# A change to a kernel

A Trainium2 kernel in Tile. Each change is traced through the code before it is run; then its result is given, and at the end why.

## The inputs

From the reference program:

~~~python
kernel_name = 'mk_decoder_postln_d1_seqx_r4_27f9b8'
~~~

The reference program's inputs, by name, type and shape:

~~~text
x: float32 [2, 1024, 256]
ctx_1024: float32 [2, 77, 256]
L0_attn_Wq: float32 [256, 1024]
L0_attn_Wk: float32 [256, 1024]
L0_attn_Wv: float32 [256, 1024]
L0_attn_Wo: float32 [1024, 256]
L0_attn_bo: float32 [256]
L0_xattn_w_q: float32 [256, 1024]
L0_xattn_w_k: float32 [256, 1024]
L0_xattn_w_v: float32 [256, 1024]
L0_xattn_w_o: float32 [1024, 256]
L0_ffn_w_r: float32 [256, 1]
L0_ffn_b_r: float32 [1]
L0_ffn_W1: float32 [256, 1024]
L0_ffn_b1: float32 [1024]
L0_ffn_W2: float32 [1024, 256]
L0_ffn_b2: float32 [256]
~~~

## The kernel

This version passes the check below. Parts that the changes do not touch are left out, as marked.

~~~python
from contextlib import ExitStack
import concourse.bass as bass
import concourse.tile as tile
from concourse import mybir
from concourse._compat import with_exitstack
from concourse.masks import make_causal_mask, make_identity, make_upper_triangular
F32 = mybir.dt.float32
U32 = mybir.dt.uint32
AF = mybir.ActivationFunctionType
ALU = mybir.AluOpType
AX = mybir.AxisListType
PSUM = bass.MemoryType.PSUM
DRAM = bass.MemoryType.DRAM
P, R32 = 128, 32
B, T, C = 2, 1024, 256
H, D = 16, 64
INNER = H * D
S = 77
FF = 1024
NT = T // P
NC = C // P
NP = INNER // P
NF = FF // P
NB = 512
KEEP = T // 2
SCALE = D**-0.5
EPS = 1e-5
MASKED = -1e30
@with_exitstack
def decoder_layer(
# ... lines 31 to 42 left out
    L0_xattn_w_o,
    L0_ffn_w_r,
    L0_ffn_b_r,
    L0_ffn_W1,
    L0_ffn_b1,
    L0_ffn_W2,
    L0_ffn_b2,
    rope_cos,
    rope_sin,
    out,
):
    nc = tc.nc
    V, A, G, TE = nc.vector, nc.scalar, nc.gpsimd, nc.tensor
    const = ctx.enter_context(tc.tile_pool(name="const", bufs=1))
    xpool = ctx.enter_context(tc.tile_pool(name="x", bufs=2))
    work = ctx.enter_context(tc.tile_pool(name="work", bufs=2))
    small = ctx.enter_context(tc.tile_pool(name="small", bufs=4))
    dram = ctx.enter_context(tc.tile_pool(name="dram", bufs=2, space=DRAM))
    turn = [0]
    def evacuate(dst, src):
        turn[0] ^= 1
        if turn[0]:
            V.tensor_copy(dst, src)
        else:
            A.copy(dst, src)
    ident = const.tile([P, P], F32)
    make_identity(nc, ident)
    causal = const.tile([P, P], F32)
    make_causal_mask(nc, causal, MASKED)
    neg_half = const.tile([P, 1], F32)
    G.memset(neg_half, -0.5)
    ones = const.tile([P, P], F32)
    G.memset(ones, 1.0)
    earlier = const.tile([P, P], F32)
    make_upper_triangular(nc, earlier, diag=False)
    place = const.tile([P, NT], F32)
    G.iota(place, [[P, NT]], 0, 1, allow_small_or_imprecise_dtypes=True)
    def load_wide(w, tag):
        t = wpool.tile([P, NC, INNER], F32, tag=tag, name=f"w_{tag}")
        nc.sync.dma_start(t, w.rearrange("(c p) n -> p c n", p=P))
        return t
    def load_tall(w):
        t = wpool.tile([P, NP, C], F32, tag="tall", name="w_tall")
        nc.sync.dma_start(t, w.rearrange("(c p) n -> p c n", p=P))
        return t
    def transposed_tile(dst, src, i, pool):
        pt = pool.tile([P, NC, P], F32, tag="t", name="pt_x")
        for c in range(NC):
            TE.transpose(pt[:, c, :], src[:, i, c * P : (c + 1) * P], ident)
        evacuate(dst[:, :, i * P : (i + 1) * P], pt)
    def layernorm(dst, y):
        st = small.tile([P, 6], F32, tag="st", name="st")
        V.bn_stats(st, y)
        mv = small.tile([P, 2], F32, tag="mv", name="mv", bufs=8)
        V.bn_aggr(mv, st)
        ve = small.tile([P, 1], F32, tag="ve", name="ve", bufs=8)
        V.tensor_scalar(ve, mv[:, 1:2], EPS, None, ALU.add)
        rs = small.tile([P, 1], F32, tag="rs", name="rs", bufs=8)
        G.tensor_tensor(rs, ve, neg_half, ALU.pow)
        return lambda: V.tensor_scalar(dst, y, mv[:, 0:1], rs, ALU.subtract, ALU.mult)
    def project_tile(attn_t, cols, w, pool, tag):
        po = pool.tile([P, C], F32, tag=tag, name="po_proj")
        for c in range(NP):
            TE.matmul(po, attn_t[:, c, cols], w[:, c, :], start=(c == 0), stop=(c == NP - 1))
        return po
    bo = const.tile([P, C], F32)
    b2 = const.tile([P, C], F32)
    b_r = const.tile([P, 1], F32)
    b1 = const.tile([P, NF], F32)
    w_r = const.tile([P, C], F32)
    cx = const.tile([S, B, C], F32)
    keys = [(b, hp) for b in range(B) for hp in range(NP)]
    groups = [(3, 1, 0), (4, 2), (5,), (6,), (7,)]
    K4 = T // R32
    early = ctx.enter_context(ExitStack())
    e1 = early.enter_context(tc.tile_pool(name="early1", bufs=1, side="right"))
    e2 = early.enter_context(tc.tile_pool(name="early2", bufs=2, side="right"))
    with (
        tc.tile_pool(name="self2", bufs=2) as s2,
        tc.tile_pool(name="self1", bufs=1) as s1,
        tc.tile_pool(name="ps_s", bufs=2, space=PSUM) as ps_s,
        tc.tile_pool(name="ring", bufs=4, space=PSUM) as ring,
    ):
        cx_t = e1.tile([P, NC, B, S], F32, name="cxT")
        cos = e1.tile([P, T], F32, tag="cos", name="cos")
        sin = e1.tile([P, T], F32, tag="sin", name="sin")
        fence = s1.tile([P, T], F32, name="fence")
        G.memset(fence[:, : T - P], 0.0)
        G.tensor_copy(fence[:, T - P :], causal)
        wo = s1.tile([P, NP, C], F32, name="wo")
        p_t = s1.tile([P, (NT + 1) * NT, P], F32, name="pT")
        attn_d = [dram.tile([NP, P, T], F32, tag="attn", name="attn_d") for _ in range(B)]
        x_ts = {}
        xs = [xpool.tile([P, NT, C + 1], F32, tag="x", name="x_0")]
        def load(t, src):
            return lambda: nc.sync.dma_start(t, src)
        def load_next(h):
            if h == 0:
                xs.append(xpool.tile([P, NT, C + 1], F32, tag="x", name="x_1"))
                G.iota(xs[1][:, :, C], [[P, NT]], T, 1, allow_small_or_imprecise_dtypes=True)
            t = slice(h * NT // 2, (h + 1) * NT // 2)
            nc.sync.dma_start(xs[1][:, t, :C], x[1].rearrange("(t p) c -> p t c", p=P)[:, t, :])
        outward = L0_attn_Wo.rearrange("(c p) n -> p c n", p=P)
        later = {
            0: [lambda: load_next(0)],
            1: [lambda: load_next(1)],
            2: [load(bo, L0_attn_bo.partition_broadcast(P))],
            3: [load(b2, L0_ffn_b2.partition_broadcast(P)), load(b_r, L0_ffn_b_r.partition_broadcast(P))],
            4: [
                load(w_r, L0_ffn_w_r.rearrange("c o -> (o c)").partition_broadcast(P)),
                load(b1, L0_ffn_b1.rearrange("(f p) -> p f", p=P)), load(cx, ctx_1024.rearrange("b s c -> s b c")),
            ],
            5: [load(wo[:, : NP // 2, :], outward[:, : NP // 2, :])],
            6: [load(wo[:, NP // 2 :, :], outward[:, NP // 2 :, :])],
        }
        NH = NT // 2
        def turn_x(b, first, last, pool=None):
            for i in range(first, last, 2):
                if i % NH == 0:
                    x_ts[b, i // NH] = e1.tile([P, NC, NB], F32, tag="xT", name=f"xT_{b}", bufs=3)
                pt = ring.tile([P, NC, 2, P], F32, tag="t", name="pt_x")
                for k in range(2):
                    for c in range(NC):
                        TE.transpose(pt[:, c, k, :], xs[b][:, i + k, c * P : (c + 1) * P], ident)
                keep = lambda pt=pt, i=i: A.copy(
                    x_ts[b, i // NH][:, :, i % NH * P : (i % NH + 2) * P], pt.rearrange("p c k q -> p c (k q)")
                )
                if b == 0 and i >= NH:
                    kept_later.append(keep)
                elif b == 0 and i == 0:
                    V.tensor_copy(x_ts[0, 0][:, :, : 2 * P], pt.rearrange("p c k q -> p c (k q)"))
                else:
                    keep()
        kept_later = []
        gate, final = [], []
        after = mybir.DependencyInfo(mybir.DependencyClass.Sync, mybir.DependencyReason.DATA)
        def begin(dst, src):
            ins = nc.sync.dma_start(dst, src)
            if gate:
                tc.add_manual_dep(ins.ins, gate.pop().ins.name, after, reason="the outputs' instructions come first")
        swapped = lambda t: t.rearrange("(h two) i n -> h two (i n)", two=2)
        pieces = [2, 1, 13, 13, 11, 10, 11, 12, 13, 12, 8, 9, 8, 8, 9, 0]
        left = [pieces[0]]
        def split(first, last, most):
            n = 4 if most == 4 and left[0] >= 8 else 2
            if left[0] < n - 1 or last - first < n * P:
                return [slice(first, last)]
            left[0] -= n - 1
            step = -(-(last - first) // n // P) * P
            return [slice(m, min(m + step, last)) for m in range(first, last, step)]
        def fill(n):
            t = ring.tile([P, NB], F32, tag="t", name="unread")
            for _ in range(n):
                TE.matmul(t, ident, ident.unsqueeze(1).to_broadcast([P, NB // P, P]), start=True, stop=True)
        class Pair:
            def __init__(self, n):
                self.n, (self.b, self.hp) = n, keys[n]
                self.pp, self.raw, self.turned, self.p, self.spans = {}, {}, {}, {}, {}
                self.w = self.kq = self.v = self.out = None
            def weights(self):
                if self.w is not None:
                    return
                self.w = e2.tile([P, NC, 3, P], F32, tag="w", name="w_pair")
                cols = slice(self.hp * P, (self.hp + 1) * P)
                for i, w in enumerate((L0_attn_Wk, L0_attn_Wq, L0_attn_Wv)):
                    begin(self.w[:, :, i, :], w.rearrange("(c p) n -> p c n", p=P)[:, :, cols])
            def project(self, of, n):
                if self.kq is None:
                    self.kq = s2.tile([P, 2, T], F32, tag="kq", name="kq")
                pp = self.pp[of, n] = ring.tile([P, NB], F32, tag="t", name="pp_kq")
                for cols in split(0, NB, 4):
                    for c in range(NC):
                        TE.matmul(
                            pp[:, cols], self.w[:, c, "kq".index(of), :], x_ts[self.b, n][:, c, cols],
                            start=(c == 0), stop=(c == NC - 1),
                        )
            def evacuated(self, of, n):
                if n not in self.raw:
                    self.raw[n] = e2.tile([P, 2, NB], F32, tag="raw", name="raw")
                A.copy(self.raw[n][:, "kq".index(of), :], self.pp[of, n])
            def swap(self, n):
                self.turned[n] = e2.tile([P, 2, NB], F32, tag="turned", name="turned")
                src, dst = swapped(self.raw[n]), swapped(self.turned[n])
                for i in range(2):
                    begin(dst[:, i, :], src[:, 1 - i, :])
            def twice(self, table, n):
                return table[:, n * NB : (n + 1) * NB].unsqueeze(1).to_broadcast([P, 2, NB])
            def cosine(self, n, E=G):
                E.tensor_tensor(self.kq[:, :, n * NB : (n + 1) * NB], self.raw[n], self.twice(cos, n), ALU.mult)
            def sine(self, n, E=G):
                E.tensor_tensor(self.turned[n], self.turned[n], self.twice(sin, n), ALU.mult)
            def rotated(self, n, E=G):
                dst = self.kq[:, :, n * NB : (n + 1) * NB]
                E.tensor_tensor(dst, dst, self.turned[n], ALU.add)
            def values(self, n):
                pv = self.pp["v", n] = ring.tile([P, NT // 2, P], F32, tag="t", name="pp_v")
                for i in range(NT // 2):
                    toks = slice(i * P, (i + 1) * P)
                    for c in range(NC):
                        TE.matmul(
                            pv[:, i, :], x_ts[self.b, 2 * n // NT][:, c, toks], self.w[:, c, 2, :],
                            start=(c == 0), stop=(c == NC - 1),
                        )
            def kept(self, n):
                if self.v is None:
                    self.v = e1.tile([P, NT, P], F32, tag="v", name="v")
                    self.v_d = dram.tile([4, R32, NT * P], F32, tag="v", name="v_d")
                A.copy(self.v[:, n : n + NT // 2, :], self.pp["v", n])
            def spread(self):
                begin(self.v_d.rearrange("r k e -> (r k) e"), self.v.rearrange("p n d -> p (n d)"))
            def copies(self):
                self.v4 = s1.tile([P, K4, P], F32, tag="v4", name="v4")
                for r in range(4):
                    (nc.scalar, nc.sync)[r % 2].dma_start(
                        self.v4[r * R32 : (r + 1) * R32, :, :].rearrange("k (c n) d -> k c (n d)", c=4),
                        self.v_d.rearrange("c k e -> k c e"),
                    )
            def scores(self, g):
                if g == 0:
                    self.sums = small.tile([P, 2, NT], F32, tag="sums", name="sums")
                spans, at = [], 0
                self.ps = [ps_s.tile([P, T], F32, tag="s", name="ps_scores") for _ in range(2)]
                for t in groups[g]:
                    end = at + (t + 1) * P
                    spans.append((t, slice(at, end)))
                    m = at
                    while m < end:
                        e = min(m - m % NB + NB, end)
                        for cols in split(m, e, 2):
                            for j in range(2):
                                rows = slice(j * D, (j + 1) * D)
                                TE.matmul(
                                    self.ps[j][:, cols], self.kq[rows, 1, t * P : (t + 1) * P],
                                    self.kq[rows, 0, cols.start - at : cols.stop - at], start=True, stop=True,
                                )
                        m = e
                    at = end
                self.spans[g] = spans
            def least(self, g, j):
                p = self.p[g, j] = s2.tile([P, T], F32, tag="p", name="p", bufs=5)
                neg = self.p[g, j, 0] = small.tile([P, len(groups[g])], F32, tag="neg", name="neg", bufs=6)
                for i, (t, span) in enumerate(self.spans[g]):
                    V.tensor_tensor_reduce(
                        p[:, span], self.ps[j][:, span], fence[:, T - (t + 1) * P :],
                        -SCALE, -MASKED, ALU.add, ALU.min, neg[:, i : i + 1],
                    )
            def exponentials(self, g, j):
                p, neg = self.p[g, j], self.p[g, j, 0]
                for i, (t, span) in enumerate(self.spans[g]):
                    A.activation(
                        p[:, span], p[:, span], AF.Exp, bias=neg[:, i : i + 1], scale=-1.0,
                        accum_out=self.sums[:, j, t : t + 1],
                    )
            def turn(self, g, j):
                for t, span in self.spans[g]:
                    first = (t, NT * (t + 1))[j]
                    step = (NT, 1)[j]
                    V.transpose(
                        p_t[:, first : first + t * step + 1 : step, :],
                        self.p[g, j][:, span].rearrange("p (n k) -> p n k", k=P),
                    )
            def sums_row(self):
                self.pr = ring.tile([2 * NT, P], F32, tag="t", name="pr_sums")
                TE.transpose(self.pr, self.sums.rearrange("p j t -> p (j t)"), ident)
            def inverse(self):
                self.inv = small.tile([2 * NT, P], F32, tag="inv", name="inv", bufs=2)
                V.reciprocal(self.inv, self.pr)
            def flat(self):
                self.inv_d = dram.tile([2, NT * P], F32, tag="inv", name="inv_d")
                begin(self.inv_d.rearrange("j (t q) -> (j t) q", q=P), self.inv)
            def along(self):
                self.over = s1.tile([P, NT, P], F32, tag="over", name="over")
                for j in range(2):
                    begin(
                        self.over[j * D : (j + 1) * D, :, :].rearrange("p t q -> p (t q)"),
                        self.inv_d[j, :].partition_broadcast(D),
                    )
            def output(self, n):
                if n == 0:
                    self.po = [ring.tile([P, NT, R32], F32, tag="t", name="po_self") for _ in range(4)]
                for k in range(4):
                    for j in range(2):
                        first = (NT * n + n, NT * (n + 1) + n)[j]
                        step = (1, NT)[j]
                        last = first + (NT - 1 - n) * step + 1
                        for r in range(k if n == NT - 1 else 0, 4):
                            rows = slice(r * R32, (r + 1) * R32)
                            ins = TE.matmul(
                                self.po[r][j * D : (j + 1) * D, n:, :],
                                self.v4[rows, NT * k + n, j * D : (j + 1) * D],
                                p_t[rows, first:last:step, k * R32 : (k + 1) * R32],
                                start=(n == 0 and k == 0), stop=(n == NT - 1 and k == r),
                            )
                if n in (1, NT - 1) and self.n < len(keys) - 1:
                    gate[:] = [ins]
                elif n == NT - 1:
                    final[:] = [ins]
            def gathered(self, r):
                if self.out is None:
                    self.out = s2.tile([P, NT, P], F32, tag="out", name="out_pair")
                A.copy(self.out[:, :, r * R32 : (r + 1) * R32], self.po[r])
            def gathered_scaled(self, r):
                if self.out is None:
                    self.out = s2.tile([P, NT, P], F32, tag="out", name="out_pair")
                span = slice(r * R32, (r + 1) * R32)
                V.tensor_tensor(self.out[:, :, span], self.po[r], self.over[:, :, span], ALU.mult)
            def scaled(self):
                G.tensor_tensor(self.out, self.out, self.over, ALU.mult)
            def store(self):
                begin(
                    attn_d[self.b][self.hp], self.out.rearrange("p t q -> p (t q)")
                )
        class Closing:
            def __init__(self, b, i):
                self.b, self.i, self.y = b, i, None
            def load(self):
                i, n = self.i, 1
                if self.b == 0:
                    self.n, at = NP, s2.tile([P, NP, P], F32, tag="at", name="attnT")
                else:
                    self.n, n = NP - 2, (2, 0, 2, 0, 1, 1, 2, 0)[i]
                    if n == 0:
                        self.at = closings[1][i - 1].whole[:, :, P:]
                        return
                    if n == 2:
                        at = s2.tile([P, 2, T], F32, tag="kq", name="attnT").rearrange("p i (c t) -> p (i c) t", t=2 * P)
                    else:
                        at = s2.tile([P, NP, P], F32, tag="at", name="attnT")
                self.whole, self.at = at, at[:, :, :P]
                if (self.b, i) == (1, 2):
                    gate[:] = final
                begin(
                    at[:, : self.n, :],
                    attn_d[self.b].rearrange("c p t -> p c t")[:, : self.n, i * P : (i + n) * P],
                )
            def project(self):
                self.xb = work.tile([P, C], F32, tag="xb", name="xb", bufs=6)
                G.tensor_tensor(self.xb, xs[self.b][:, self.i, :C], bo, ALU.add)
                if (self.b, self.i) == (0, NT - 1):
                    self.po = ps_s.tile([P, T], F32, tag="s", name="po_proj")[:, :C]
                else:
                    self.po = ring.tile([P, C], F32, tag="t", name="po_proj")
                for c in range(NP):
                    of = self.at[:, c, :] if c < self.n else pairs[c - NP].out[:, self.i, :]
                    TE.matmul(self.po, of, wo[:, c, :], start=(c == 0), stop=(c == NP - 1))
            def keep(self):
                self.y = work.tile([P, C], F32, tag="y", name="y", bufs=6)
                A.copy(self.y, self.po)
                self.po = self.y
            def norm(self):
                if self.y is None:
                    self.y = work.tile([P, C], F32, tag="y", name="y", bufs=6)
                V.tensor_tensor(self.y, self.po, self.xb, ALU.add)
                self.finish = layernorm(xs[self.b][:, self.i, :C], self.y)
        steps = [
            ("Eq0", 1), ("Ek0", 1), ("Ev4", 1), ("Eq1", 1), ("a0", 0), ("R40", -1), ("S0", 0), ("T00", 0), ("T01", 0),
            ("s1", 0), ("V0", -1), ("a1", 0), ("V1", -1), ("d0", 1), ("B", -2), ("S1", 0), ("V2", -1), ("T10", 0),
            ("V3", -1), ("V4", -1), ("T11", 0), ("S2", 0), ("X00", 0), ("V5", -1), ("R00", 0), ("X01", 0), ("R01", 0),
            ("c0", 1), ("Z", -15), ("X11", 0), ("T20", 0), ("V6", -1), ("T21", 0), ("V7", -1), ("w", 1), ("X10", 0),
            ("X20", 0), ("O1", -1), ("S3", 0), ("R10", 0), ("O0", -1), ("R11", 0), ("Q", -1), ("s0", 1), ("O3", -1),
            ("T31", 0), ("l", 0), ("C", 0), ("O2", -1), ("X31", 0), ("Pk1", 1), ("T30", 0), ("I", -1), ("Pv0", 2),
            ("X30", 0), ("M", -2), ("R20", 0), ("Ek1", 1), ("d1", 1), ("R31", 0), ("Ev0", 2), ("D", -1), ("S4", 0),
            ("R30", 0), ("Pq1", 2), ("L", 3), ("W", -2), ("A", 0), ("c1", 1), ("X21", 0), ("Pq0", 2), ("T41", 0),
            ("Pk0", 2), ("X41", 0), ("T40", 0), ("R21", 0), ("R41", 0), ("X40", 0), ("Pv4", 2),
        ]
        pairs = [Pair(n) for n in range(len(keys))]
        acts = {
            "P": lambda a, x: a.values(int(x[1])) if x[0] == "v" else a.project(x[0], int(x[1])),
            "E": lambda a, x: a.kept(int(x[1])) if x[0] == "v" else a.evacuated(x[0], int(x[1])),
            "d": lambda a, x: a.swap(int(x)),
            "c": lambda a, x: a.cosine(int(x)),
# ... lines 414 to 419 left out
            "T": lambda a, x: a.least(int(x[0]), int(x[1])),
# ... lines 421 to 431 left out
        opening = """
            1L 0Pk0 0Ek0 0Pq0 0Eq0 0H 0h 0Pq1 0c0 0d0 0s0 0a0 0Pk1 0Pv4 0Pv0 0Eq1 0S0 0Ek1 0Ev0 1Pk1 0T00 0d1 0Ev4 0T01
            1Pq1 0X00 0c1 0s1 0X01 1Eq1 1Ek1 1Pv0 0a1 0S1 2L 0R00 0w 0R01 1d1 1Pv4 1c1 1Pq0 1Pk0 0T10 0T11 0S2 1Ev4 0T21
            1Eq0 1Ek0 1d0 0X10 1Ev0 0l 1s1 1w 0X11 2Pq1 0T20 0R10 0S3 0R11 0X21 0X20 0T30 2Pk0 1a1 0T31 0X30 1c0 0S4
            0X31 0R20 1s0 0R30 0R21 1a0 2Eq1 0T40 3L 2Pv4 0T41 2Pv0 0X40 0X41 2Ek0 0R31 0R40 2Pq0 2Ev4 1S0 0R41 1T00
            2Eq0 2Ev0 0V0 1T01 0V1 2d0 0V2 1S1 1T11 0V3 1X00 0V4 0V5 1T10 1S2 1X01 1X11 1R00 0V6 0V7 2w 1X10 0O0 1T20
            1T21 1S3 1R10 1R01 0O1 2c0 1l 1X20 1T31 2Pk1 0O3 1T30 0O2 3Pv4 0Q 2Ek1 1S4 2c1 1X30 2s0 1X21 3Pq1 1R20 3Ev4
            3Pv0 2a0 1R11 3Pk0 0I 1T41 2d1 1R30 1X31 3Pq0 1T40 2S0 1R21 1X41 1X40 1R31 1R40 0D 1R41 2T00 3Ek0 2s1 3Eq1
            4L 2a1 3Eq0 3Ev0 1V0 1V1 3d0 0B 2T01 2X00 1V2 2S1 1V3 1V4 2T10 2T11 1V5 2R00 2S2 2X01 2T20 2T21 1V6 2X11
            2R01 1V7 3c0
        """
        ending = """
            14X10 12M 14X20 14S3 13O0 15s0 14X21 14R11 14R20 14l 13O1 14T31 14T30 14R21 14X30 14X31 15Pk1 15w 13Q 13I
            14S4 15Ek1 14T40 12W 4C 14T41 14X41 13O2 14R10 15a0 15d1 14R31 13O3 14R30 13D 14X40 15c1 14R40 14R41 15S0 4Y
            15T00 14V0 15T01 15X00 14V1 14V2 15X01 15s1 15a1 14V3 5A 13B 15R00 15S1 15T10 14V4 6A 15X10 14V5 15T11 15S2
            14V6 14V7 15X11 15R01 15T21 15l 15T20 13M 14O3 15S3 7A 15X20 5C 15X21 15R10 15T30 14O0 15T31 15R11 15X30
            15R21 14O1 15R30 15X31 13W 15S4 15R20 15T41 15T40 14Q 5U 14O2 15X41 14I 15R31 15X40 6C 15Q 2= 14D 15I 15R40
            6U 15R41 15V0 4Z 14B 5Y 15V1 15V2 0f 15V3 14M 1f 7C 15V4 15V5 5Z 6Y 15V6 6Z 15D 15V7 15B 2f 15O1 15O3 7U 0n
            15O2 15O0 0F 1F 2F 3f 1g 3F 2g 3g 7Y 4f 3z 0N 5f 7Z 4F 5F 1z 6f 6F 4g 0g 7f 2z 5g 5z 4z 6g 7F 7g 1N 6z 7z 0z
        """
        closings = [[Closing(b, i) for i in range(NT)] for b in range(B)]
        closing = {
            "A": (0, Closing.load), "C": (0, Closing.project), "Y": (0, Closing.norm), "Z": (0, lambda a: a.finish()),
            "U": (0, Closing.keep),
            "f": (1, Closing.load), "F": (1, Closing.project), "g": (1, Closing.norm), "z": (1, lambda a: a.finish()),
        }
        done, last = set(), len(keys) - 1
        def do(n, step):
            if (n, step) in done or not 0 <= n < (NT if step in closing else len(keys)):
                return
            if step in closing:
                b, act = closing[step]
                act(closings[b][n])
            elif step == "H":
                turn_x(0, NH, NT)
            elif step == "h":
                for keep in kept_later:
# ... lines 469 to 471 left out
            elif step == "n":
                turn_context()
            else:
                if n == last and step[0] == "O":
                    pairs[n].gathered_scaled(int(step[1]))
# ... lines 477 to 488 left out
        def follow(text):
            for item in text.split():
                step = item.lstrip("0123456789")
                n = int(item[: -len(step)])
                fill(n) if step == "=" else do(n, step)
        half = INNER // 2
        wide, tall = {}, []
        def load_cross(n):
            if n == 0:
                wide["k"] = [e1.tile([P, NC, half], F32, tag="xT", name="w_k2", bufs=3) for _ in range(2)]
                wide["q"] = [e2.tile([P, NC, half], F32, tag="turned", name="w_q2") for _ in range(2)]
                todo = (("k", L0_xattn_w_k), ("q", L0_xattn_w_q))
            else:
                wide["v"] = [e2.tile([P, NC, half], F32, tag="raw", name="w_v2") for _ in range(2)]
                tall.extend(e1.tile([P, NP // 2, C], F32, tag=tag, name="w_o2") for tag in ("cos", "sin"))
# ... lines 504 to 512 left out
        def turn_context():
            pt = ps_s.tile([P, T], F32, tag="s", name="pt_cx")[:, : NC * B * S].rearrange("p (c b s) -> p c b s", c=NC, b=B)
            for b in range(B):
                for c in range(NC):
                    TE.transpose(pt[:, c, b, :], cx[:, b, c * P : (c + 1) * P], ident[:S, :S])
            A.copy(cx_t, pt)
        with tc.manual_schedule():
# ... lines 520 to 531 left out
            for period in range(-8, len(keys)):
                for step, further in steps:
# ... lines 534 to 539 left out
                    elif step == "Z":
                        do(period - NP - 3, "Z")
                    else:
                        do(period + further, step)
                    if (last - 2, "V7") in done:
                        break
                else:
                    continue
                break
            follow(ending)
        x1s = xs
    HS = H * S
    NK = -(-HS // P)
    def pool(name, bufs, **more):
        return ctx.enter_context(tc.tile_pool(name=name, bufs=bufs, reuse_waits="tile", **more))
    c1 = pool("cross1", 1)
    c2 = pool("cross2", 2)
    ps_x = pool("ps_x", 2, space=PSUM)
    ring = pool("ring2", 4, space=PSUM)
    wqk = c1.tile([P, NC, B, H, S], F32, name="wqk")
    packed = [c1.tile([P, NK, C], F32, name=f"packed_{b}") for b in range(B)]
    vo_d = dram.tile([B, HS, C], F32, tag="vo", name="vo_d", bufs=1)
    class Prepare:
        def __init__(self):
            self.held = ExitStack()
            self.pool = self.held.enter_context(tc.tile_pool(name="prepare", bufs=1, reuse_waits="tile"))
        def context(self, of):
            t = self.pool.tile([P, NP, B, S], F32, name=f"{of}T")
            for h2 in range(0, NP, 2):
                pk = ring.tile([P, 2, B, S], F32, tag="t", name=f"pp_{of}2")
                for i in range(2):
                    w, hp = wide[of], h2 + i
                    m = NP // len(w)
                    for c in range(NC):
                        TE.matmul(
                            pk[:, i, :, :].rearrange("p b s -> p (b s)"),
                            w[hp // m][:, c, hp % m * P : (hp % m + 1) * P],
# ... lines 577 to 579 left out
                evacuate(t[:, h2 : h2 + 2, :, :], pk)
            return t
        def turn(self):
            self.wq_t = self.pool.tile([P, NP, C], F32, name="wqT")
            for h2 in range(0, NP, 2):
                pt = ring.tile([P, 2, C], F32, tag="t", name="pt_w")
                w = wide["q"][h2 * 2 // NP]
                for i in range(2):
                    hp = (h2 + i) % (NP // 2)
                    for c in range(NC):
                        TE.transpose(pt[:, i, c * P : (c + 1) * P], w[:, c, hp * P : (hp + 1) * P], ident)
                evacuate(self.wq_t[:, h2 : h2 + 2, :], pt)
        def fold_keys(self, k_t):
            for c in range(NC):
                for h0 in range(0, NP, 3):
                    n = min(3, NP - h0)
                    pa = ps_x.tile([P, 2, NB], F32, tag="sx", name="ps_wqk")
# ... lines 597 to 610 left out
        def fold_values(self, v_t, b, first=0, last=NP, keep=evacuate):
            if first == 0:
                self.vo = self.pool.tile([S, H, C], F32, name=f"vo_{b}")
            vo = self.vo
            heads = vo.rearrange("s (n j) c -> s n j c", j=2)
            for h0 in range(first, last, 2):
                pb = [ring.tile([S, 2, C], F32, tag="t", name="ps_vo") for _ in range(2)]
# ... lines 618 to 633 left out
    HH = H // 2
    Q = HH // 2
    NK2 = KEEP // P
    rows = out.rearrange("b t c -> (b t) c")
    sync = mybir.DependencyInfo(mybir.DependencyClass.Sync, mybir.DependencyReason.DATA)
    def disjoint(ins, group):
        tc.declare_no_dep(ins.ins, group=group, reason="other rows")
        tc.add_to_no_dep_group(group, ins.ins)
        return ins.ins
    class Router:
        def __init__(self, b):
            self.b, self.x2, self.scattered = b, x1s[b], []
            self.route = fp.tile([P, NT], F32, tag="route", name="route")
            self.count = fp.tile([P, NT], F32, tag="count", name="count")
            self.sums = [fp.tile([P, 4 + NT], F32, tag=f"sum{i}", name="sums") for i in range(4)]
            for t in self.sums:
                G.memset(t, 0.0)
            self.every = f1.tile([P, T], F32, tag="every", name="every")
            self.comp = dram.tile([T, C + 1], F32, tag="comp", name="comp")
        def weigh(self, i):
            dead = fp.tile([P, C], F32, tag="dead", name="dead")
            V.tensor_tensor_reduce(
                dead, self.x2[:, i, :C], w_r, 1.0, b_r, ALU.mult, ALU.add, self.route[:, i : i + 1]
            )
        def spread(self, first, last, copy=A.copy):
            for m in range(first, last, 4):
                e = min(m + 4, last)
                pt = ring.tile([P, 4, P], F32, tag="t", name="pt_r")
                for i in range(m, e):
                    TE.transpose(pt[:, i - m, :], self.route[:, i : i + 1].to_broadcast([P, P]), ident)
                copy(self.every[:, m * P : e * P], pt[:, : e - m, :].rearrange("p i n -> p (i n)"))
        def reach(self, i, first, last):
            dead = fp.tile([P, T], F32, tag="reach", name="reach")
            V.tensor_scalar(
                dead[:, : (last - first) * P], self.every[:, first * P : last * P], self.route[:, i : i + 1],
                self.count[:, i : i + 1] if first else 0.0, ALU.is_ge, ALU.add,
                accum_out=self.count[:, i : i + 1],
            )
        def select(self):
            s0, s1, s2, s3 = self.sums
            V.tensor_scalar(s0[:, 4:], self.count, KEEP - 0.5, None, ALU.is_lt)
            for src, dst, n in ((s0, s1, 1), (s1, s2, 2), (s2, s3, 4)):
                V.tensor_tensor(dst[:, 4:], src[:, 4:], src[:, 4 - n : 4 + NT - n], ALU.add)
        def slots(self):
            s0, s3 = self.sums[0], self.sums[3]
            pp = ring.tile([P, NT + 1], F32, tag="t", name="pp_slot")
            TE.matmul(pp, ones, s3[:, 3:], start=True, stop=False)
            TE.matmul(pp[:, :NT], earlier, s0[:, 4:], start=False, stop=True)
            self.above = fp.tile([P, NT + 1], F32, tag="above", name="above")
            V.tensor_copy(self.above, pp)
            ahead, number = self.above[:, :NT], self.above[:, NT : NT + 1]
            rest = fp.tile([P, NT], F32, tag="rest", name="rest")
            V.scalar_tensor_tensor(rest, place, number, ahead, ALU.add, ALU.subtract)
            less = fp.tile([P, NT], F32, tag="less", name="less")
            V.tensor_tensor(less, ahead, rest, ALU.subtract)
            V.tensor_tensor(less, less, s0[:, 4:], ALU.mult)
            self.slot = fp.tile([P, NT], U32, tag="slot", name="slot")
            V.tensor_tensor(self.slot, rest, less, ALU.add)
        def scatter(self, first, last, behind=None):
            for i in range(first, last):
                ins = G.indirect_dma_start(
                    self.comp[:, :], bass.IndirectOffsetOnAxis(ap=self.slot[:, i : i + 1], axis=0),
                    self.x2[:, i, :], None,
                )
                self.scattered.append(disjoint(ins, f"comp{self.b}"))
                if behind:
                    tc.add_manual_dep(ins.ins, behind.name, sync, reason="the weights of a tile come first")
        def load(self):
            self.left = fp.tile([P, NK2], U32, tag="left", name="left")
            V.tensor_scalar(self.left, place[:, :NK2], self.above[:, NT : NT + 1], None, ALU.is_ge)
            self.kept, self.rows = [], []
            for h in range(2):
                t = f1.tile([P, NK2, C + 1], F32, tag=f"kept{h}", name="kept")
                ins = nc.sync.dma_start(
                    t, self.comp[h * KEEP : (h + 1) * KEEP, :].rearrange("(j p) c -> p j c", p=P)
                )
                for of in self.scattered:
                    tc.add_manual_dep(ins.ins, of.name, sync, reason="all rows are there")
                self.kept.append(t)
        def ready(self):
            x2 = self.kept[0][:, :, :C]
            self.plus = fp.tile([P, NK2, C], F32, tag="plus", name="plus")
            V.tensor_tensor(self.plus, x2, b2.unsqueeze(1).to_broadcast([P, NK2, C]), ALU.add)
            self.double = fp.tile([P, NK2, C], F32, tag="double", name="double")
            V.tensor_tensor(self.double, x2, x2, ALU.add)
        def numbers(self):
            for t in self.kept:
                r = fp.tile([P, NK2], U32, tag="rows", name="rows", bufs=4)
                V.tensor_copy(r, t[:, :, C])
                self.rows.append(r)
        def write(self, h, j, z):
            ins = G.indirect_dma_start(
                rows, bass.IndirectOffsetOnAxis(ap=self.rows[h][:, j : j + 1], axis=0), z, None
            )
            disjoint(ins, "out")
        def turn(self):
            self.x_t = f1.tile([P, NC, KEEP], F32, tag="x2T", name="x2T")
            for j in range(0, NK2, 2):
                pt = ring.tile([P, NC, 2, P], F32, tag="t", name="pt_x")
                for i in range(2):
                    for c in range(NC):
                        TE.transpose(pt[:, c, i, :], self.kept[0][:, j + i, c * P : (c + 1) * P], ident)
                A.copy(self.x_t[:, :, j * P : (j + 2) * P], pt.rearrange("p c i q -> p c (i q)"))
        def hidden(self, f0, midst=None, when=2):
            if f0 == 0:
                self.h_t = f1.tile([P, NF, KEEP], F32, tag="h", name="hT")
            ph = ps_x.tile([P, 2, NB], F32, tag="sx", name="pp_h")
# ... lines 741 to 750 left out
        def layer(self, j):
            po = ring.tile([P, C], F32, tag="t", name="po_ffn")
            for f in range(NF):
                TE.matmul(
                    po, self.h_t[:, f, j * P : (j + 1) * P], w2[:, f, :], start=(f == 0), stop=(f == NF - 1)
                )
            y = fp.tile([P, C], F32, tag="yf", name="y", bufs=5)
            V.tensor_tensor(y, po, self.plus[:, j, :], ALU.add)
            V.copy_predicated(y, self.left[:, j : j + 1].to_broadcast([P, C]), self.double[:, j, :])
            return self.finish(0, j, y)
        def finish(self, h, j, y):
            last = layernorm(y, y)
            def write():
                last()
                self.write(h, j, y)
            return write
        def skipped(self, j):
            x2 = self.kept[1][:, j, :C]
            y = fp.tile([P, C], F32, tag="yf", name="y", bufs=5)
            V.tensor_tensor(y, x2, x2, ALU.add)
            return self.finish(1, j, y)
    class Tile_:
        def __init__(self, b, i):
            self.b, self.i = b, i
            self.x1 = x1s[b][:, i, :C]
        def turn(self):
            self.x_t = c2.tile([P, NC, P], F32, tag="x1T", name="x1T", bufs=3)
            pt = ring.tile([P, NC, P], F32, tag="t", name="pt_x")
            for c in range(NC):
                TE.transpose(pt[:, c, :], self.x1[:, c * P : (c + 1) * P], ident)
            A.copy(self.x_t, pt)
        def scores(self, hh):
            if hh == 0:
                self.e = c2.tile([P, H, S], F32, tag="e", name="e")
            ps = ps_x.tile([P, 2, NB], F32, tag="sx", name="ps_cross")
            for g in range(2):
                h = hh * HH + g * Q
                for c in range(NC):
                    TE.matmul(
                        ps[:, g, : Q * S], self.x_t[:, c, :],
                        wqk[:, c, self.b, h : h + Q, :].rearrange("p h s -> p (h s)"),
                        start=(c == 0), stop=(c == NC - 1),
                    )
            sc = ps[:, :, : Q * S].rearrange("p g (h s) -> p g h s", h=Q)
            top = small.tile([P, 2, Q], F32, tag="top2", name="top2")
            V.tensor_reduce(top, sc, AX.X, ALU.max, negate=True)
            e = self.e[:, hh * HH : (hh + 1) * HH, :]
            V.tensor_tensor(
                e.rearrange("p (g h) s -> p g h s", g=2), sc,
                top.unsqueeze(3).to_broadcast([P, 2, Q, S]), ALU.add,
            )
            A.activation(e, e, AF.Exp)
        def weights(self, hh):
            e = self.e[:, hh * HH : (hh + 1) * HH, :]
            sums = small.tile([P, HH], F32, tag="sums2", name="sums2")
            V.tensor_reduce(sums, e, AX.X, ALU.add)
            inv = small.tile([P, HH], F32, tag="inv2", name="inv2")
            V.reciprocal(inv, sums)
            G.tensor_tensor(e, e, inv.unsqueeze(2).to_broadcast([P, HH, S]), ALU.mult)
        def transposes(self, ahead=None):
            self.p_t = c2.tile([P, NK, P], F32, tag="pT2", name="pT2")
            e = self.e.rearrange("p h s -> p (h s)")
            for m in range(0, NK, 4):
                n = min(4, NK - m)
                pt = ring.tile([P, 4, P], F32, tag="t", name="pt_p2")
# ... lines 816 to 819 left out
                if ahead and m + n == NK:
                    ahead.x_t = c2.tile([P, NC, P], F32, tag="x1T", name="x1T", bufs=3)
# ... lines 822 to 829 left out
        def output(self, midst=None, when=NK // 2):
            po = ring.tile([P, C], F32, tag="t", name="po_cross")
            for k in range(NK):
                if midst and k == when:
                    midst()
                w = min(P, HS - k * P)
                TE.matmul(po, self.p_t[:w, k, :], packed[self.b][:w, k, :], start=(k == 0), stop=(k == NK - 1))
            y = work.tile([P, C], F32, tag="y", name="y", bufs=6)
            V.tensor_tensor(y, po, self.x1, ALU.add)
            last = layernorm(self.x1, y)
            def close():
                last()
                routers[self.b].weigh(self.i)
            return close
    tiles = [Tile_(b, i) for b in range(B) for i in range(NT)]
    def reaches(r, tiles_, first, last):
        for i in tiles_:
            r.reach(i, first, last)
    with tc.manual_schedule(engines={TE.engine, V.engine, A.engine}):
        first = Prepare()
# ... lines 850 to 919 left out
        def last_counts():
            r1.spread(7, NT, V.tensor_copy)
            reaches(r1, range(7), 7, NT)
            r1.reach(7, 0, NT)
            r1.select()
# ... lines 925 to 945 left out
_INS = [
# ... lines 947 to 950 left out
def _rope_tables():
    import numpy as np
    inv_freq = np.float32(1.0) / np.float32(10000.0) ** (np.arange(0, D, 2, dtype=np.float32) / np.float32(D))
    ang = np.arange(T, dtype=np.float32)[:, None] * inv_freq[None, :].astype(np.float32)
    cos = np.repeat(np.cos(ang).T, 2, axis=0)
    sin = np.repeat(np.sin(ang).T, 2, axis=0)
    sin[0::2] *= -1
    two = lambda a: np.ascontiguousarray(np.concatenate([a, a]).astype(np.float32))
    return {"rope_cos": two(cos), "rope_sin": two(sin)}
def kernel(**inputs):
# ... lines 961 to 966 left out
    for name, a in given.items():
        arrays[f"in_{name}_dram"] = a
        args.append(nc.dram_tensor(f"in_{name}_dram", a.shape, mybir.dt.from_np(a.dtype), kind="ExternalInput").ap())
    args.append(nc.dram_tensor("out_0_dram", (B, T, C), F32, kind="ExternalOutput").ap())
# ... lines 971 to 975 left out
~~~

## The check

Each version is built for the chip and then run in the instruction-level simulator with its race detector on. The run must end, and the outputs must be finite and agree with the reference within bounds. A version can fail by a data race, a semaphore race, a deadlock, NaN or inf, wrong values, a read of memory that it has not written, or a refusal by the build. The simulator fills memory that was never written with NaN and refuses most reads of bytes that still belong to an earlier tile. Tile gives a tile its slot at its first write; tiles of one tag take their slots in the order in which the code first writes them, while other ready work may be reordered; a deadlock over slots is found when the kernel is built.

## Change 1, to the kernel above

~~~diff
--- before.py
+++ after.py
@@ -67,8 +67,6 @@
             A.copy(dst, src)
     ident = const.tile([P, P], F32)
     make_identity(nc, ident)
-    causal = const.tile([P, P], F32)
-    make_causal_mask(nc, causal, MASKED)
     neg_half = const.tile([P, 1], F32)
     G.memset(neg_half, -0.5)
     ones = const.tile([P, P], F32)
@@ -106,14 +104,12 @@
             TE.matmul(po, attn_t[:, c, cols], w[:, c, :], start=(c == 0), stop=(c == NP - 1))
         return po
     bo = const.tile([P, C], F32)
-    b2 = const.tile([P, C], F32)
     b_r = const.tile([P, 1], F32)
     b1 = const.tile([P, NF], F32)
-    w_r = const.tile([P, C], F32)
     cx = const.tile([S, B, C], F32)
     keys = [(b, hp) for b in range(B) for hp in range(NP)]
     groups = [(3, 1, 0), (4, 2), (5,), (6,), (7,)]
-    K4 = T // R32
+    K4 = T // R32 // 2
     early = ctx.enter_context(ExitStack())
     e1 = early.enter_context(tc.tile_pool(name="early1", bufs=1, side="right"))
     e2 = early.enter_context(tc.tile_pool(name="early2", bufs=2, side="right"))
@@ -128,9 +124,10 @@
         sin = e1.tile([P, T], F32, tag="sin", name="sin")
         fence = s1.tile([P, T], F32, name="fence")
         G.memset(fence[:, : T - P], 0.0)
-        G.tensor_copy(fence[:, T - P :], causal)
+        make_causal_mask(nc, fence[:, T - P :], MASKED)
         wo = s1.tile([P, NP, C], F32, name="wo")
-        p_t = s1.tile([P, (NT + 1) * NT, P], F32, name="pT")
+        p_t = s1.tile([P, 4, (NT + 1) * NT, R32], F32, name="pT")
+        far = s1.tile([P, 4, NT // 2 + 1, NT // 2, R32], F32, name="far")
         attn_d = [dram.tile([NP, P, T], F32, tag="attn", name="attn_d") for _ in range(B)]
         x_ts = {}
         xs = [xpool.tile([P, NT, C + 1], F32, tag="x", name="x_0")]
@@ -147,9 +144,8 @@
             0: [lambda: load_next(0)],
             1: [lambda: load_next(1)],
             2: [load(bo, L0_attn_bo.partition_broadcast(P))],
-            3: [load(b2, L0_ffn_b2.partition_broadcast(P)), load(b_r, L0_ffn_b_r.partition_broadcast(P))],
+            3: [load(b_r, L0_ffn_b_r.partition_broadcast(P))],
             4: [
-                load(w_r, L0_ffn_w_r.rearrange("c o -> (o c)").partition_broadcast(P)),
                 load(b1, L0_ffn_b1.rearrange("(f p) -> p f", p=P)), load(cx, ctx_1024.rearrange("b s c -> s b c")),
             ],
             5: [load(wo[:, : NP // 2, :], outward[:, : NP // 2, :])],
@@ -245,11 +241,12 @@
                         )
             def kept(self, n):
                 if self.v is None:
-                    self.v = e1.tile([P, NT, P], F32, tag="v", name="v")
-                    self.v_d = dram.tile([4, R32, NT * P], F32, tag="v", name="v_d")
-                A.copy(self.v[:, n : n + NT // 2, :], self.pp["v", n])
+                    self.v = {}
+                self.v[n] = e1.tile([P, NH, P], F32, tag=f"v{n}", name="v", bufs=(1, 3)[n // NH])
+                A.copy(self.v[n], self.pp["v", n])
             def spread(self):
-                begin(self.v_d.rearrange("r k e -> (r k) e"), self.v.rearrange("p n d -> p (n d)"))
+                self.v_d = dram.tile([4, R32, NH * P], F32, tag="v", name="v_d")
+                begin(self.v_d.rearrange("r k e -> (r k) e"), self.v[0].rearrange("p n d -> p (n d)"))
             def copies(self):
                 self.v4 = s1.tile([P, K4, P], F32, tag="v4", name="v4")
                 for r in range(4):
@@ -279,7 +276,7 @@
                     at = end
                 self.spans[g] = spans
             def least(self, g, j):
-                p = self.p[g, j] = s2.tile([P, T], F32, tag="p", name="p", bufs=5)
+                p = self.p[g, j] = s2.tile([P, T], F32, tag="p", name="p", bufs=4)
                 neg = self.p[g, j, 0] = small.tile([P, len(groups[g])], F32, tag="neg", name="neg", bufs=6)
                 for i, (t, span) in enumerate(self.spans[g]):
                     V.tensor_tensor_reduce(
@@ -298,9 +295,16 @@
                     first = (t, NT * (t + 1))[j]
                     step = (NT, 1)[j]
                     V.transpose(
-                        p_t[:, first : first + t * step + 1 : step, :],
-                        self.p[g, j][:, span].rearrange("p (n k) -> p n k", k=P),
+                        p_t[:, :, first : first + t * step + 1 : step, :].rearrange("p c n q -> p n c q"),
+                        self.p[g, j][:, span].rearrange("p (n c q) -> p n c q", c=4, q=R32),
                     )
+            def joined(self):
+                for k in range(4):
+                    for r in range(4):
+                        begin(
+                            far[k * R32 : (k + 1) * R32, r, :, :, :].rearrange("p m t q -> p m (t q)"),
+                            p_t[r * R32 : (r + 1) * R32, k, NH * NT :, :].rearrange("p (m t) q -> p m (t q)", t=NT)[:, :, NH * R32 :],
+                        )
             def sums_row(self):
                 self.pr = ring.tile([2 * NT, P], F32, tag="t", name="pr_sums")
                 TE.transpose(self.pr, self.sums.rearrange("p j t -> p (j t)"), ident)
@@ -320,18 +324,27 @@
             def output(self, n):
                 if n == 0:
                     self.po = [ring.tile([P, NT, R32], F32, tag="t", name="po_self") for _ in range(4)]
-                for k in range(4):
-                    for j in range(2):
-                        first = (NT * n + n, NT * (n + 1) + n)[j]
-                        step = (1, NT)[j]
-                        last = first + (NT - 1 - n) * step + 1
-                        for r in range(k if n == NT - 1 else 0, 4):
-                            rows = slice(r * R32, (r + 1) * R32)
+                def across(j, i, m):
+                    first = (m * i + i, m * (i + 1) + i)[j]
+                    step = (1, m)[j]
+                    return slice(first, first + (NT - 1 - n) * step + 1, step)
+                heads = [slice(j * D, (j + 1) * D) for j in range(2)]
+                if n < NH:
+                    for k in range(4):
+                        for j, cols in enumerate(heads):
+                            for r in range(4):
+                                rows = slice(r * R32, (r + 1) * R32)
+                                ins = TE.matmul(
+                                    self.po[r][cols, n:, :], self.v4[rows, NH * k + n, cols],
+                                    p_t[rows, k, across(j, n, NT), :], start=(n == 0 and k == 0), stop=False,
+                                )
+                else:
+                    for r in range(4):
+                        for j, cols in enumerate(heads):
                             ins = TE.matmul(
-                                self.po[r][j * D : (j + 1) * D, n:, :],
-                                self.v4[rows, NT * k + n, j * D : (j + 1) * D],
-                                p_t[rows, first:last:step, k * R32 : (k + 1) * R32],
-                                start=(n == 0 and k == 0), stop=(n == NT - 1 and k == r),
+                                self.po[r][cols, n:, :], self.v[NH][:, n - NH, cols],
+                                far[:, r, :, :, :].rearrange("p m t q -> p (m t) q")[:, across(j, n - NH, NH), :],
+                                start=False, stop=(n == NT - 1),
                             )
                 if n in (1, NT - 1) and self.n < len(keys) - 1:
                     gate[:] = [ins]
@@ -403,7 +416,7 @@
             ("T31", 0), ("l", 0), ("C", 0), ("O2", -1), ("X31", 0), ("Pk1", 1), ("T30", 0), ("I", -1), ("Pv0", 2),
             ("X30", 0), ("M", -2), ("R20", 0), ("Ek1", 1), ("d1", 1), ("R31", 0), ("Ev0", 2), ("D", -1), ("S4", 0),
             ("R30", 0), ("Pq1", 2), ("L", 3), ("W", -2), ("A", 0), ("c1", 1), ("X21", 0), ("Pq0", 2), ("T41", 0),
-            ("Pk0", 2), ("X41", 0), ("T40", 0), ("R21", 0), ("R41", 0), ("X40", 0), ("Pv4", 2),
+            ("Pk0", 2), ("X41", 0), ("T40", 0), ("R21", 0), ("R41", 0), ("J", 0), ("X40", 0), ("Pv4", 2),
         ]
         pairs = [Pair(n) for n in range(len(keys))]
         acts = {
@@ -417,6 +430,7 @@
             "l": lambda a, x: a.copies(),
             "L": lambda a, x: a.weights(),
             "S": lambda a, x: a.scores(int(x)),
+            "J": lambda a, x: a.joined(),
             "T": lambda a, x: a.least(int(x[0]), int(x[1])),
             "X": lambda a, x: a.exponentials(int(x[0]), int(x[1])),
             "R": lambda a, x: a.turn(int(x[0]), int(x[1])),
@@ -433,20 +447,20 @@
             1L 0Pk0 0Ek0 0Pq0 0Eq0 0H 0h 0Pq1 0c0 0d0 0s0 0a0 0Pk1 0Pv4 0Pv0 0Eq1 0S0 0Ek1 0Ev0 1Pk1 0T00 0d1 0Ev4 0T01
             1Pq1 0X00 0c1 0s1 0X01 1Eq1 1Ek1 1Pv0 0a1 0S1 2L 0R00 0w 0R01 1d1 1Pv4 1c1 1Pq0 1Pk0 0T10 0T11 0S2 1Ev4 0T21
             1Eq0 1Ek0 1d0 0X10 1Ev0 0l 1s1 1w 0X11 2Pq1 0T20 0R10 0S3 0R11 0X21 0X20 0T30 2Pk0 1a1 0T31 0X30 1c0 0S4
-            0X31 0R20 1s0 0R30 0R21 1a0 2Eq1 0T40 3L 2Pv4 0T41 2Pv0 0X40 0X41 2Ek0 0R31 0R40 2Pq0 2Ev4 1S0 0R41 1T00
+            0X31 0R20 1s0 0R30 0R21 1a0 2Eq1 0T40 3L 2Pv4 0T41 2Pv0 0X40 0X41 2Ek0 0R31 0R40 2Pq0 2Ev4 1S0 0R41 0J 1T00
             2Eq0 2Ev0 0V0 1T01 0V1 2d0 0V2 1S1 1T11 0V3 1X00 0V4 0V5 1T10 1S2 1X01 1X11 1R00 0V6 0V7 2w 1X10 0O0 1T20
             1T21 1S3 1R10 1R01 0O1 2c0 1l 1X20 1T31 2Pk1 0O3 1T30 0O2 3Pv4 0Q 2Ek1 1S4 2c1 1X30 2s0 1X21 3Pq1 1R20 3Ev4
-            3Pv0 2a0 1R11 3Pk0 0I 1T41 2d1 1R30 1X31 3Pq0 1T40 2S0 1R21 1X41 1X40 1R31 1R40 0D 1R41 2T00 3Ek0 2s1 3Eq1
+            3Pv0 2a0 1R11 3Pk0 0I 1T41 2d1 1R30 1X31 3Pq0 1T40 2S0 1R21 1X41 1X40 1R31 1R40 0D 1R41 1J 2T00 3Ek0 2s1 3Eq1
             4L 2a1 3Eq0 3Ev0 1V0 1V1 3d0 0B 2T01 2X00 1V2 2S1 1V3 1V4 2T10 2T11 1V5 2R00 2S2 2X01 2T20 2T21 1V6 2X11
             2R01 1V7 3c0
         """
         ending = """
             14X10 12M 14X20 14S3 13O0 15s0 14X21 14R11 14R20 14l 13O1 14T31 14T30 14R21 14X30 14X31 15Pk1 15w 13Q 13I
-            14S4 15Ek1 14T40 12W 4C 14T41 14X41 13O2 14R10 15a0 15d1 14R31 13O3 14R30 13D 14X40 15c1 14R40 14R41 15S0 4Y
+            14S4 15Ek1 14T40 12W 4C 14T41 14X41 13O2 14R10 15a0 15d1 14R31 13O3 14R30 13D 14X40 15c1 14R40 14R41 14J 15S0 4Y
             15T00 14V0 15T01 15X00 14V1 14V2 15X01 15s1 15a1 14V3 5A 13B 15R00 15S1 15T10 14V4 6A 15X10 14V5 15T11 15S2
             14V6 14V7 15X11 15R01 15T21 15l 15T20 13M 14O3 15S3 7A 15X20 5C 15X21 15R10 15T30 14O0 15T31 15R11 15X30
             15R21 14O1 15R30 15X31 13W 15S4 15R20 15T41 15T40 14Q 5U 14O2 15X41 14I 15R31 15X40 6C 15Q 2= 14D 15I 15R40
-            6U 15R41 15V0 4Z 14B 5Y 15V1 15V2 0f 15V3 14M 1f 7C 15V4 15V5 5Z 6Y 15V6 6Z 15D 15V7 15B 2f 15O1 15O3 7U 0n
+            6U 15R41 15J 15V0 4Z 14B 5Y 15V1 15V2 0f 15V3 14M 1f 7C 15V4 15V5 5Z 6Y 15V6 6Z 15D 15V7 15B 2f 15O1 15O3 7U 0n
             15O2 15O0 0F 1F 2F 3f 1g 3F 2g 3g 7Y 4f 3z 0N 5f 7Z 4F 5F 1z 6f 6F 4g 0g 7f 2z 5g 5z 4z 6g 7F 7g 1N 6z 7z 0z
         """
         closings = [[Closing(b, i) for i in range(NT)] for b in range(B)]
@@ -559,6 +573,10 @@
     wqk = c1.tile([P, NC, B, H, S], F32, name="wqk")
     packed = [c1.tile([P, NK, C], F32, name=f"packed_{b}") for b in range(B)]
     vo_d = dram.tile([B, HS, C], F32, tag="vo", name="vo_d", bufs=1)
+    b2 = c1.tile([P, C], F32, name="b2")
+    w_r = c1.tile([P, C], F32, name="w_r")
+    nc.sync.dma_start(w_r, L0_ffn_w_r.rearrange("c o -> (o c)").partition_broadcast(P))
+    nc.sync.dma_start(b2, L0_ffn_b2.partition_broadcast(P))
     class Prepare:
         def __init__(self):
             self.held = ExitStack()
~~~

### Trace

1. The diff, hunk by hunk.
- `causal` leaves `const`, and `make_causal_mask` now writes `fence[:, T - P :]`.
- `b2` and `w_r` move from `const` to pool `cross1`, with two sync DMAs there.
- `K4` goes from 32 to 16, which halves `v4`.
- `p_t` becomes `[P, 4, 72, 32]`, and `far` `[P, 4, 5, 4, 32]` is new.
- `v` is split into tags `v0` (1 slot) and `v4` (3 slots) of `e1`. `v_d` shrinks and is created in `spread`.
- Tag `p` goes from 5 slots to 4.
- `turn` writes the new layout. `joined` copies part of `p_t` to `far` by 16 DMAs.
- `output` uses `v4`/`p_t` for n < 4 and `v[4]`/`far` for n >= 4.
- Step `J` enters `steps`, `acts`, `opening` and `ending`.

2. Mask and moved constants. `G.memset(fence[:, : T - P], 0.0)` and the mask cover all 1024 columns before `least` reads them. `b2` and `w_r` are each written by a DMA before `Router.ready` and `weigh` read those names. This closes on the two `nc.sync.dma_start` lines.

3. Layout of `p_t`. Does `turn` still place each cell correctly? VectorE transposes 32x32 blocks, as the Trainium skill states. Partition 32r+kk, column block c therefore holds key 32c+kk for query 32r+q. The new target is `p_t[32r+kk, c, idx, q]`. For j=0, t=7: idx = 7, 15, ..., 63, that is 8n+t. For j=1, t=7: idx = 64..71, that is 8(t+1)+n. The two heads fill complementary triangles of a 9x8 grid, so all 72 cells are written.

4. `joined` and the indices of `output`. The source `p_t[r rows, k, 32:, :]` is viewed as 5 rows of 256, then cut at 128, giving grid rows 4..8 and columns 4..7. So `far[32k+kk, r, m, t', q]` holds grid row 4+m, column 4+t', with all 128 keys on partitions. For n=4, j=0, `across` gives 0..3. For n=7, j=1: first = 4*4+3 = 19, one element of 20. For n=3, j=1 in `p_t`: 35, 43, ..., 67, below 72. The operand `self.v[NH][:, n - NH, cols]` is 128 keys by 64, and the output is 64 rows. The indices agree.

5. PSUM groups. `start=(n == 0 and k == 0)` covers all 256 columns of each `po[r]`, for both head halves, which lie in different quadrants. Later matmuls add. Masked keys contribute zeros, so losing the `range(k, 4)` skip does not alter sums.

6. `v` and `v4`. `v4` has 4 c by 4 n entries, read at `NH * k + n`, which matches `"k (c n) d -> k c (n d)"`. Tag `v0` with one slot: `0w` precedes `1Ev0`, `1w` precedes `2Ev0`, and in `steps` `("w", 1)` precedes `("Ev0", 2)`. Tag `v4` with three slots: `3Ev4` comes after `0V7` in `opening`; in a period, Ev4 of p+1 needs the slot of p-2, whose V7 ran one period earlier. Both are satisfied.

7. Space in the self phase, in bytes per partition.
- const about 4736, x 16448, work 12288, small about 2750.
- self2: kq 16384, p 16384, out 8192, at 8192.
- self1: fence 4096, wo 8192, pT 36864, far 10240, v4 8192, over 4096.
- early1: cxT 1232, cos and sin 8192, xT 12288, v 8192. early2: 22528.
- Total about 209490, against about 212992 (208 KiB). The version before is 512 more, so it fits.
The cross phase grows by about 3.5 KB while `early` is open. Its visible total is near 205 KB, with some of Prepare's lines left out.

8. Tag `p`, four slots. A slot is taken by `least` (T, first write on VectorE) and released after `turn` (R, last read, also VectorE). Can every T get a slot before the R that must free it?
Pair 0: T00 T01, R00 R01, then T10 T11 T21 T20 make four live. R10 and R11 leave two, T30 and T31 make four, and R20 R30 R21 leave one. T40, T41, R31, R40 and R41 bring the count to zero before `1T00`.
Steady period: R40 of the previous pair leaves zero; T00 T01 T10 T11 make four; R00 R01, then T20 T21 make four; R10 R11, then T31 T30 make four; R20 R31 R30 leave one; T41 and T40 make three. Counted as a free pool, four suffice there.

9. Pair 1 in `opening`. The order of its T and R items is: `1T00`, `1T01`, `1T11`, `1T10`, `1R00`, `1T20`, `1T21`, `1R10`, `1R01`.
Live counts: 1, 2, 3, 4, then 3 after `1R00`, then 4 after `1T20` (tiles 01, 11, 10, 20). `1T21` needs a fifth tile. The next release is `1R10`, which the text places after `1T21` ("1T21 1S3 1R10 1R01"). Five slots covered this exactly.

10. Could `1R10` overtake `1T21`? Both are VectorE work, traced inside `with tc.manual_schedule():`, which names no engine subset, while the later one lists `engines={TE.engine, V.engine, A.engine}`. The name and the argument indicate that the traced order is kept on every engine here. VectorE runs its queue strictly in order, as the Trainium skill says. So `1T21` waits for a slot that only a later VectorE instruction frees: a cycle. Pair 2 repeats it: `2T00 2T01 2T10 2T11`, `2R00`, `2T20`, `2T21`, and only then `2R01`.

11. Placement of `J`. In `opening`, `0R40` and `1R40` precede `0J` and `1J`. In `steps` the end reads `("R41", 0), ("J", 0), ("X40", 0)`, while `R40` appears only as `("R40", -1)`, in the next period. For pairs 2 to 13, `joined` thus copies query tile 7 of head j=0 before `X40` and `R40` have produced it. The cells still hold the previous pair's weights, so keys 512..1023 of those queries would get finite but wrong weights. The dependencies order the stale read before the later write, so this would be a value fault, not a race. Part of `do` is left out, and nothing printed moves `R40` earlier.

12. Weighing. Two faults stand. The slot cycle at `1T21` would be found when the kernel is built, before any value exists. The stale copy from `J` would show only if the scheduler let `1R10` pass `1T21`. The forecast is a deadlock over tag `p`, with wrong values as the alternative.

Verdict before the run: it deadlocks (chance of passing: 3 in 100).

### Result

The version deadlocked.

~~~text
DeadlockException: Deadlock detected!
Tile p_679 (needed by I-681, InstCustomDveAnt from kernel.py::282) is waiting for a slot of tag 'p' (without tag= or offset=, a tile's tag is its name) of pool 'self2' (bufs=4); all of that tag's slots are held by p_501, p_581, p_636, p_676.
Tile ps_scores_683 (needed by I-685, InstMatmult from kernel.py::271) is waiting for a slot of tag 's' of pool 'ps_s' (bufs=2); all of that tag's slots are held by ps_scores_641, ps_scores_682.
If the tiles on a line above must be live at the same time, raise bufs= for their tag or give some of them another tag.
  line 989, in kernel: with tile.TileContext(nc) as tc:
~~~

## Trying a fix

Steps 9 and 10: `p_679` is `1T21`; `p_501`, `p_581`, `p_636`, `p_676` are tiles 01, 11, 10, 20; `ps_scores_683` queues behind. `1T30`, `2T21`, `14T41`, `15T31` also need a fifth. Its 4096 bytes exceed step 7's room, so releases move earlier; step 11's `J` follows `R40`.

~~~diff
--- before.py
+++ after.py
@@ -409,5 +409,5 @@
                 self.finish = layernorm(xs[self.b][:, self.i, :C], self.y)
         steps = [
-            ("Eq0", 1), ("Ek0", 1), ("Ev4", 1), ("Eq1", 1), ("a0", 0), ("R40", -1), ("S0", 0), ("T00", 0), ("T01", 0),
+            ("Eq0", 1), ("Ek0", 1), ("Ev4", 1), ("Eq1", 1), ("a0", 0), ("R40", -1), ("J", -1), ("S0", 0), ("T00", 0), ("T01", 0),
             ("s1", 0), ("V0", -1), ("a1", 0), ("V1", -1), ("d0", 1), ("B", -2), ("S1", 0), ("V2", -1), ("T10", 0),
             ("V3", -1), ("V4", -1), ("T11", 0), ("S2", 0), ("X00", 0), ("V5", -1), ("R00", 0), ("X01", 0), ("R01", 0),
@@ -417,5 +417,5 @@
             ("X30", 0), ("M", -2), ("R20", 0), ("Ek1", 1), ("d1", 1), ("R31", 0), ("Ev0", 2), ("D", -1), ("S4", 0),
             ("R30", 0), ("Pq1", 2), ("L", 3), ("W", -2), ("A", 0), ("c1", 1), ("X21", 0), ("Pq0", 2), ("T41", 0),
-            ("Pk0", 2), ("X41", 0), ("T40", 0), ("R21", 0), ("R41", 0), ("J", 0), ("X40", 0), ("Pv4", 2),
+            ("Pk0", 2), ("X41", 0), ("T40", 0), ("R21", 0), ("R41", 0), ("X40", 0), ("Pv4", 2),
         ]
         pairs = [Pair(n) for n in range(len(keys))]
@@ -450,14 +450,14 @@
             0X31 0R20 1s0 0R30 0R21 1a0 2Eq1 0T40 3L 2Pv4 0T41 2Pv0 0X40 0X41 2Ek0 0R31 0R40 2Pq0 2Ev4 1S0 0R41 0J 1T00
             2Eq0 2Ev0 0V0 1T01 0V1 2d0 0V2 1S1 1T11 0V3 1X00 0V4 0V5 1T10 1S2 1X01 1X11 1R00 0V6 0V7 2w 1X10 0O0 1T20
-            1T21 1S3 1R10 1R01 0O1 2c0 1l 1X20 1T31 2Pk1 0O3 1T30 0O2 3Pv4 0Q 2Ek1 1S4 2c1 1X30 2s0 1X21 3Pq1 1R20 3Ev4
-            3Pv0 2a0 1R11 3Pk0 0I 1T41 2d1 1R30 1X31 3Pq0 1T40 2S0 1R21 1X41 1X40 1R31 1R40 0D 1R41 1J 2T00 3Ek0 2s1 3Eq1
-            4L 2a1 3Eq0 3Ev0 1V0 1V1 3d0 0B 2T01 2X00 1V2 2S1 1V3 1V4 2T10 2T11 1V5 2R00 2S2 2X01 2T20 2T21 1V6 2X11
-            2R01 1V7 3c0
+            1R10 1T21 1S3 1R01 0O1 2c0 1l 1X20 1T31 2Pk1 0O3 1R11 1T30 0O2 3Pv4 0Q 2Ek1 1S4 2c1 1X30 2s0 1X21 3Pq1 1R20 3Ev4
+            3Pv0 2a0 3Pk0 0I 1T41 2d1 1R30 1X31 3Pq0 1T40 2S0 1R21 1X41 1X40 1R31 1R40 0D 1R41 1J 2T00 3Ek0 2s1 3Eq1
+            4L 2a1 3Eq0 3Ev0 1V0 1V1 3d0 0B 2T01 2X00 1V2 2S1 1V3 1V4 2T10 2T11 1V5 2R00 2S2 2X01 2T20 2R01 2T21 1V6 2X11
+            1V7 3c0
         """
         ending = """
             14X10 12M 14X20 14S3 13O0 15s0 14X21 14R11 14R20 14l 13O1 14T31 14T30 14R21 14X30 14X31 15Pk1 15w 13Q 13I
-            14S4 15Ek1 14T40 12W 4C 14T41 14X41 13O2 14R10 15a0 15d1 14R31 13O3 14R30 13D 14X40 15c1 14R40 14R41 14J 15S0 4Y
+            14S4 15Ek1 14T40 14R10 12W 4C 14T41 14X41 13O2 15a0 15d1 14R31 13O3 14R30 13D 14X40 15c1 14R40 14R41 14J 15S0 4Y
             15T00 14V0 15T01 15X00 14V1 14V2 15X01 15s1 15a1 14V3 5A 13B 15R00 15S1 15T10 14V4 6A 15X10 14V5 15T11 15S2
-            14V6 14V7 15X11 15R01 15T21 15l 15T20 13M 14O3 15S3 7A 15X20 5C 15X21 15R10 15T30 14O0 15T31 15R11 15X30
+            14V6 14V7 15X11 15R01 15T21 15l 15T20 13M 14O3 15S3 7A 15X20 5C 15X21 15R10 15T30 14O0 15R11 15T31 15X30
             15R21 14O1 15R30 15X31 13W 15S4 15R20 15T41 15T40 14Q 5U 14O2 15X41 14I 15R31 15X40 6C 15Q 2= 14D 15I 15R40
             6U 15R41 15J 15V0 4Z 14B 5Y 15V1 15V2 0f 15V3 14M 1f 7C 15V4 15V5 5Z 6Y 15V6 6Z 15D 15V7 15B 2f 15O1 15O3 7U 0n
~~~

Recounted through `opening`, the periods and `ending`, tag `p` now peaks at four, and every moved turn still follows its exponentials. `J` at -1 follows `R40` and precedes both the next pair's turns and `V4`, after the older pair's `V7` has read `far`. No bytes are added. The remaining risks are left-out schedule lines, the full-height matmuls sharing banks with row tiles, and the 4-D transpose; a pass is likelier than not. Chance of passing: 77 in 100.

The patched version passed the check.

The pass bears out the new orders with four `p` slots; the patched version was not run on a chip. This run does not separate the five moved turns from the moved `J`. The patch cures the fault and keeps `bufs=4`. It gives up some freedom: five VectorE turns now stand ahead of a later `least`, which must wait for their exponentials.

## Why change 1 failed

A tile keeps its slot from its first write to its last use. Where one engine's kept order holds both, the use that frees a slot must stand before the write that needs it. Before the change, `bufs=5` let these hand-written orders hold one tile more. The place of `J` is not part of the deadlock that the message reports. Where Tile's own dependencies are left to order it, a copy such as `joined` must be traced after every write whose value it is to copy, `R40` included: they do not order it after a write traced later.

On a chip. The build stops while the instructions are being ordered, so no program exists and nothing reaches a chip.

The trace in hindsight. Steps 9 and 10 decided it. Step 10 inferred from `tc.manual_schedule()` that VectorE keeps the traced order; the deadlock agrees with that. Step 8's two walks recount correctly, but it did not walk `ending`, where `14T41` before `14R10` and `15T31` before `15R11` would also need a fifth slot (not reached by the run). Step 11's fault stands in the printed code but was never run by itself; the patched version has `("R40", -1), ("J", -1)`. Step 11 rested partly on left-out lines of `do`, and step 7's cross-phase total on left-out lines of `Prepare`.

To carry over. When a change lowers `bufs` of a tag under a manual schedule, count the live tiles through every hand-written order separately, first write against last use, since one order may fit the smaller count while another needs the old one.
